# A change to a kernel

A Trainium2 kernel in Tile for eight cores. Each change is traced through the code before it is run; then its result is given, and at the end why.

## The inputs

From the reference program:

~~~python
kernel_name = 'mk_seq_postln_d1_jaxref_r4_0ffbc5'
_drawn_inputs = setup_float32
def setup_float32(seed: int=0):
    np.random.seed(seed)
    _w = jnp.asarray
    def _L0_attn_setup():
        import math
        import jax, jax.numpy as jnp
        import numpy as np
        NUM_HEAD = 16
        EMB = 512
        HEAD_DIM = EMB // NUM_HEAD
        B, T = (2, 512)
        def get_slopes(n):
            start = 2 ** (-2 ** (-(math.log2(n) - 3)))
            return np.array([start * start ** i for i in range(n)], dtype=np.float32)
        key = jax.random.key(0)
        ks = jax.random.split(key, 5)
        x = jax.random.normal(ks[0], (B, T, EMB), jnp.float32)
        def w(k, scale=0.02):
            return jax.random.normal(k, (EMB, EMB), jnp.float32) * scale
        return {'x': x, 'Wq': w(ks[1]), 'bq': jnp.zeros((EMB,), jnp.float32), 'Wk': w(ks[2]), 'bk': jnp.zeros((EMB,), jnp.float32), 'Wv': w(ks[3]), 'bv': jnp.zeros((EMB,), jnp.float32), 'Wo': w(ks[4], scale=0.02 / math.sqrt(24)), 'bo': jnp.zeros((EMB,), jnp.float32)}
    _L0_attn_in = _L0_attn_setup()
    def _L0_ffn_setup():
        import jax, jax.numpy as jnp
        import numpy as np
        D_MODEL = 512
        D_FF = 2048
        N_EXPERTS = 4
        B, S = (2, 512)
        key = jax.random.key(0)
        ks = jax.random.split(key, 6)
        scale = 0.02
        return {'hidden_states': jax.random.normal(ks[0], (B, S, D_MODEL), dtype=jnp.float32), 'Wr': jax.random.normal(ks[1], (D_MODEL, N_EXPERTS), dtype=jnp.float32) * scale, 'br': jnp.zeros((N_EXPERTS,), dtype=jnp.float32), 'Wg': jax.random.normal(ks[2], (N_EXPERTS, D_MODEL, D_FF), dtype=jnp.float32) * scale, 'Wu': jax.random.normal(ks[3], (N_EXPERTS, D_MODEL, D_FF), dtype=jnp.float32) * scale, 'Wd': jax.random.normal(ks[4], (N_EXPERTS, D_FF, D_MODEL), dtype=jnp.float32) * scale}
    _L0_ffn_in = _L0_ffn_setup()
    _d = {'L0_attn_x': _L0_attn_in['x'], 'L0_attn_Wq': _L0_attn_in['Wq'], 'L0_attn_bq': _L0_attn_in['bq'], 'L0_attn_Wk': _L0_attn_in['Wk'], 'L0_attn_bk': _L0_attn_in['bk'], 'L0_attn_Wv': _L0_attn_in['Wv'], 'L0_attn_bv': _L0_attn_in['bv'], 'L0_attn_Wo': _L0_attn_in['Wo'], 'L0_attn_bo': _L0_attn_in['bo'], 'L0_ffn_Wr': _L0_ffn_in['Wr'], 'L0_ffn_br': _L0_ffn_in['br'], 'L0_ffn_Wg': _L0_ffn_in['Wg'], 'L0_ffn_Wu': _L0_ffn_in['Wu'], 'L0_ffn_Wd': _L0_ffn_in['Wd']}
    _x0 = _d['L0_attn_x']
    _d['L0_attn_x'] = jax.random.normal(jax.random.fold_in(jax.random.key(0), 1), (4, 512, 512), dtype=_x0.dtype)
    del _x0
    return _d
def setup_float32(seed=0):
    import zlib
    import numpy as np
    out = dict(_drawn_inputs(seed))
    spreads = {'L0_attn_bq': (0.0, 0.8),
     'L0_attn_bk': (0.0, 0.8),
     'L0_attn_bv': (0.0, 0.8),
     'L0_attn_bo': (0.0, 0.1),
     'L0_ffn_br': (0.0, 0.394)}
    factors = {'L0_attn_Wq': 8.0, 'L0_attn_Wk': 8.0, 'L0_attn_Wv': 4.601, 'L0_attn_Wo': 3.733}
    for name, (base, spread) in spreads.items():
        noise = np.random.default_rng([zlib.crc32(name.encode()), seed]).standard_normal(out[name].shape)
        drawn = base * np.exp(spread * noise) if base else spread * noise
        out[name] = jnp.asarray(drawn.astype(out[name].dtype))
    for name, factor in factors.items():
        out[name] = (out[name] * factor).astype(out[name].dtype)
    return out
def setup_inputs():
    return {k: jnp.asarray(v).astype(jnp.bfloat16) for k, v in setup_float32(0).items()}
~~~

## The kernel

This version passes the check below.

~~~python
import math
import numpy as np
import ml_dtypes
import concourse.bass as bass
from concourse import mybir
from concourse.libnrt import (
    PhysicalAddress,
    get_dma_mask_from_physical,
    logical_to_physical_core_id,
)
from concourse.kernels.custom_comms.operand import DstId, remote_transfer
BF = mybir.dt.bfloat16
F32 = mybir.dt.float32
I32 = mybir.dt.int32
I16 = mybir.dt.int16
ALU = mybir.AluOpType
ACTF = mybir.ActivationFunctionType
AX = mybir.AxisListType
NEG = -1e30
FILL = (0, 0, 0, 0)
SLOPES = np.array([2.0 ** (-0.5 * (h + 1)) for h in range(16)], dtype=np.float32)
def input_shard_spec():
    return {
        "L0_attn_x": (("core_a", "core_b"), None, None),
        "L0_ffn_Wg": (None, None, "hbm"),
        "L0_ffn_Wu": (None, None, "hbm"),
        "L0_ffn_Wd": (None, "hbm", None),
    }
def _tile_of(c, t):
    return c if t == 0 else 3 - c
def _consts():
    base = np.zeros((2, 128, 768), np.float32)
    kaug = np.zeros((2, 128, 512), np.float32)
    p = np.arange(128)
    cm = np.zeros((2, 128, 256), np.float32)
    for c in range(2):
        order = [c, 1 - c, 3 - c, 2 + c]
        kpos = np.concatenate([t * 128 + p for t in order])
        for t, off, nk in ((0, 0, 256), (1, 256, 512)):
            q = _tile_of(c, t) * 128 + p
            k = kpos[:nk] if t == 0 else kpos.reshape(4, 128)[[0, 2, 1, 3]].reshape(-1)
            base[c, :, off : off + nk] = np.where(
                k[None, :] <= q[:, None], (k[None, :] - 256).astype(np.float32), NEG
            )
        ma = np.zeros(512)
        mb = np.zeros(512)
        if c == 0:
            ma[128:256] = NEG
        else:
            mb[384:512] = NEG
        for j in range(4):
            for r, v in enumerate((kpos - 256.0, np.ones(512), ma, mb)):
                kaug[c, 32 * j + r] = v
    tri = (p[:, None] < p[None, :]).astype(np.float32)
    e0 = np.zeros((128, 128))
    e0[0] = 1.0
    e01 = np.zeros((128, 128))
    e01[0:2] = 1.0
    offr = np.zeros((128, 8))
    offr[0] = np.tile([0.0, -512.0, 512.0, -1024.0], 2)
    offr[1] = np.tile([0.0, 1.0, 0.0, 1.0], 2)
    cst = np.concatenate([tri, np.ones((128, 128)), NEG * (p[:, None] > p[None, :]), e0, e01, offr], axis=1)
    fc = np.zeros((128, 64), np.float32)
    fc[:, 0:8] = np.tile([4.0, 3.0, 2.0, 1.0], 2)
    fc[:, 16:24] = np.tile([1.0, -1.0, 1.0, -1.0], 2)
    fc[:, 48] = -0.5
    for g in range(4):
        fc[:, 49 + g] = 1.0 / (math.sqrt(32.0) * SLOPES[4 * g + p // 32])
    fc[:, 24:32] = 128.0 * np.arange(8)[None, :] + p[:, None]
    iota = np.tile(np.arange(1024, dtype=np.int16)[None, :], (128, 1))
    b = ml_dtypes.bfloat16
    return base.astype(b), kaug.astype(b), cst.astype(b), fc, iota
def _phys(arm, r):
    return logical_to_physical_core_id(arm.logical - arm.logical % 8 + r, arm.node_id_4, trn_type="TRN2")
def _send(tcc, arm, jobs):
    transfers = []
    for r, mask, sem, src, dst in jobs:
        ph = _phys(arm, r)
        pa = PhysicalAddress.from_phys(ph)
        m = get_dma_mask_from_physical(arm.pa.phys, ph) & mask
        transfers.append(
            remote_transfer(
                dst_ids=[DstId(rid=pa.rid, pnc=pa.pnc)],
                dma_engine_mask=m,
                remote_sem=sem.sem,
                src=src,
                dst=dst,
            )
        )
    tcc.remote_dma_fused(transfers)
def kernel(tc, ins, outs):
    nc = tc.nc
    out = outs[0]
    x = ins["L0_attn_x"]
    Pool = mybir.EngineType.Pool
    ALL8 = [list(range(8))]
    d = {k.replace("L0_attn_", "").replace("L0_ffn_", ""): v for k, v in ins.items()}
    base_np, kaug_np, cst_np, fc_np, iota_np = _consts()
    base_d = nc.inline_tensor(base_np, name="c_base")
    kaug_d = nc.inline_tensor(kaug_np, name="c_kaug")
    ident_d = nc.inline_tensor(np.eye(128).astype(ml_dtypes.bfloat16), name="c_ident")
    cst_d = nc.inline_tensor(cst_np, name="c_cst")
    fc_d = nc.inline_tensor(fc_np, name="c_fc")
    iota_d = nc.inline_tensor(iota_np, name="c_iota")
    with tc.sbuf_pool(name="sb", bufs=1) as sb, tc.sbuf_pool(name="wk", bufs=2) as wk, tc.psum_pool(
        name="ps", bufs=1
    ) as ps, tc.manual_schedule(engines={mybir.EngineType.PE, mybir.EngineType.Activation, mybir.EngineType.DVE, mybir.EngineType.SP}):
        def S(shape, dt, name, tag=None):
            return sb.tile(shape, dt, name=name, tag=tag or name)
        rings = {}
        for tag, n in (("s", 2), ("t", 4), ("o", 2)):
            rings[tag] = [ps.tile([128, 512], F32, name=f"bank_{tag}{i}", tag=f"bank_{tag}{i}") for i in range(n)]
        def P(tag, dt=F32):
            bank = rings[tag].pop(0)
            rings[tag].append(bank)
            return bank if dt == F32 else bank[:].bitcast(BF)
        zt = S([128, 512], BF, "zt")
        nc.vector.memset(zt[:], 0.0)
        brow = S([128, 1032], BF, "brow")
        nc.vector.memset(brow[:], 0.0)
        def warm(n):
            for _ in range(n):
                bank = P("t")
                nc.tensor.matmul(bank[:], lhsT=zt[:, 0:128], rhs=zt[:], start=True, stop=True)
        for bank in rings["s"] + rings["o"] + rings["t"]:
            nc.tensor.matmul(bank[:], lhsT=zt[:, 0:128], rhs=zt[:], start=True, stop=True)
        ident_t = S([128, 128], BF, "ident")
        nc.scalar.dma_start(out=ident_t[:], in_=ident_d[:, :])
        ident = ident_t[:]
        wkk = S([128, 4, 512], BF, "wkk")
        nc.scalar.dma_start(out=wkk[:], in_=d["Wk"].rearrange("(k p) n -> p k n", p=128))
        wr = S([128, 4, 4], BF, "wr")
        pid_sp = nc.sync.partition_id()
        c = pid_sp % 2
        first_sp = pid_sp == 0
        xs = S([128, 2, 512], BF, "xs")
        for i, tl in enumerate((c, 3 - c)):
            nc.sync.dma_start(out=xs[:, i, :], in_=x[0, bass.ds(tl * 128, 128), :])
        bqk = S([128, 2, 4], BF, "bqk")
        nc.sync.dma_start(out=bqk[:, 1, :], in_=d["bk"].rearrange("(g p) -> p g", p=128))
        nc.sync.dma_start(out=bqk[:, 0, :], in_=d["bq"].rearrange("(g p) -> p g", p=128))
        fcs = S([128, 64], F32, "fcs")
        nc.scalar.dma_start(out=fcs[:], in_=fc_d[:, :])
        wq = S([128, 4, 512], BF, "wq")
        nc.sync.dma_start(out=wq[:], in_=d["Wq"].rearrange("(k p) n -> p k n", p=128))
        base = S([128, 768], BF, "base")
        nc.sync.dma_start(out=base[:], in_=base_d[bass.ds(c, 1), :, :].rearrange("o p n -> (o p) n"))
        wv = S([128, 4, 512], BF, "wv")
        cst = S([128, 648], BF, "cst")
        nc.gpsimd.dma_start(out=brow[0:1, 0:512], in_=d["bv"].rearrange("(o n) -> o n", o=1))
        qaugt = S([128, 4, 2, 128], BF, "qaugt")
        qaugm = [qaugt[:, g] for g in range(4)]
        kaug = S([128, 512], BF, "kaug")
        nc.gpsimd.dma_start(out=brow[0:1, 512:1024], in_=d["bo"].rearrange("(o n) -> o n", o=1))
        for i in range(2):
            nc.gpsimd.dma_start(
                out=brow[0:1, 1024 + 4 * i : 1028 + 4 * i], in_=d["br"].rearrange("(o n) -> o n", o=1)
            )
        KO = S([128, 4, 256], BF, "KO")
        KP = S([128, 4, 256], BF, "KP")
        XO = S([128, 2, 512], BF, "XO")
        gate = S([1, 64], BF, "gate")
        wo = S([128, 4, 512], BF, "wo")
        iota = S([128, 1024], I16, "iota")
        wg, wu, wd = [], [], []
        for e in range(4):
            wgu = S([128, 2, 4, 1024], BF, f"wgu{e}")
            wg.append(wgu[:, 0])
            wu.append(wgu[:, 1])
            wd.append(S([128, 8, 512], BF, f"wd{e}"))
        def load_gu(r, hf):
            for e in (2 * r, 2 * r + 1):
                for w, src in ((wg[e], d["Wg"]), (wu[e], d["Wu"])):
                    nc.sync.dma_start(
                        out=w[:, :, 512 * hf : 512 * hf + 512],
                        in_=src[e, :, 512 * hf : 512 * hf + 512].rearrange("(k p) n -> p k n", p=128),
                    )
        def load_d(r):
            for e in (2 * r, 2 * r + 1):
                nc.sync.dma_start(out=wd[e][:], in_=d["Wd"][e].rearrange("(f p) n -> p f n", p=128))
        def load_early():
            nc.sync.dma_start(out=gate[0:1, 0:32], in_=KO[0:1, 0, 0:32])
            nc.sync.dma_start(out=wv[:], in_=d["Wv"].rearrange("(k p) n -> p k n", p=128))
            nc.sync.dma_start(out=cst[:], in_=cst_d[:, :])
            nc.sync.dma_start(out=kaug[:], in_=kaug_d[bass.ds(c, 1), :, :].rearrange("o p n -> (o p) n"))
            nc.sync.dma_start(out=wr[:], in_=d["Wr"].rearrange("(k p) n -> p k n", p=128))
        def load_first():
            nc.sync.dma_start(out=gate[0:1, 0:32], in_=VP[0:1, 0, 0, 0:32])
            nc.sync.dma_start(out=wo[:], in_=d["Wo"].rearrange("(k p) n -> p k n", p=128))
            nc.sync.dma_start(out=iota[:], in_=iota_d[:, :])
            load_gu(0, 0)
            load_gu(1, 0)
            load_gu(0, 1)
        def load_second():
            nc.sync.dma_start(out=gate[0:1, 32:64], in_=XO[0:1, 0, 0:32])
            load_gu(1, 1)
            load_d(0)
            load_d(1)
        tri = cst[:, 0:128]
        ones = cst[:, 128:256]
        msk = cst[:, 256:384]
        e0 = cst[:, 384:512]
        e01 = cst[:, 512:640]
        offr = cst[:, 640:648]
        QTz = [S([128, 4, 256], BF, f"QTz{g}") for g in range(4)]
        for g in range(4):
            nc.vector.memset(QTz[g][:].rearrange("p j n -> p (j n)"), 0.0)
        nc.vector.memset(qaugt[:].rearrange("p g t n -> p (g t n)"), 0.0)
        nc.vector.memset(qaugt[:].rearrange("p g t (j n) -> p (g t j) n", n=32)[:, :, 0:1], 1.0)
        for t in range(2):
            nc.vector.memset(
                qaugt[:, :, t, :].rearrange("p g (j n) -> p g j n", n=32)[:, :, :, 2 + t : 3 + t], 1.0
            )
        bf32 = S([128, 2, 4], F32, "bf32")
        nc.vector.tensor_copy(out=bf32[:, 1, :], in_=bqk[:, 1, :])
        nc.vector.tensor_tensor(out=bf32[:, 0, :], in0=bqk[:, 0, :], in1=fcs[:, 49:53], op=ALU.mult)
        VO = S([128, 2, 16, 33], BF, "VO")
        VP = S([128, 2, 16, 33], BF, "VP")
        nc.vector.memset(VO[:, :, :, 32:33], 1.0)
        xT = S([128, 4, 256], BF, "xT")
        for half in range(2):
            pt = P("o", BF)
            for q in range(4):
                k, i = 2 * half + q // 2, q % 2
                nc.tensor.transpose(pt[:, 128 * q : 128 * q + 128], xs[:, i, 128 * k : 128 * k + 128], ident)
            dst = xT[:, 2 * half : 2 * half + 2, :].rearrange("p k n -> p (k n)")
            if half == 0:
                nc.scalar.copy(out=dst, in_=pt[:, 0:512])
            else:
                nc.vector.tensor_copy(out=dst, in_=pt[:, 0:512])
        QT = [S([128, 256], BF, f"QT{g}") for g in range(4)]
        def kblk(g, sl):
            return (KP if sl % 2 else KO)[:, g, 128 * (sl // 2) : 128 * (sl // 2) + 128]
        def vblk(sl, h):
            return (VP if sl % 2 else VO)[:, sl // 2, h, :]
        def kproj(g):
            pk = P("t")
            for k in range(4):
                nc.tensor.matmul(
                    pk[:, 0:256], lhsT=wkk[:, k, 128 * g : 128 * g + 128], rhs=xT[:, k, :], start=k == 0, stop=k == 3
                )
            if g != 1:
                nc.scalar.activation(
                    out=KO[:, g, :], in_=pk[:, 0:256], func=ACTF.Identity, bias=bf32[:, 1, g : g + 1], scale=1.0
                )
            else:
                nc.vector.tensor_scalar(
                    out=KO[:, g, :], in0=pk[:, 0:256], scalar1=bf32[:, 1, g : g + 1], scalar2=None, op0=ALU.add
                )
        def qproj(g):
            pq = P("t")
            for k in range(4):
                nc.tensor.matmul(
                    pq[:, 0:256], lhsT=wq[:, k, 128 * g : 128 * g + 128], rhs=xT[:, k, :], start=k == 0, stop=k == 3
                )
            qb = bf32[:, 0, g : g + 1]
            qs = fcs[:, 49 + g : 50 + g]
            if g == 0:
                nc.scalar.activation(
                    out=QTz[g][0:32, 0, :], in_=pq[0:32, 0:256], func=ACTF.Identity, bias=bf32[0:32, 0, g : g + 1],
                    scale=fcs[0:32, 49 + g : 50 + g],
                )
                nc.scalar.activation(out=QT[g][:], in_=pq[:, 0:256], func=ACTF.Identity, bias=qb, scale=qs)
                for j in range(1, 4):
                    r = slice(32 * j, 32 * j + 32)
                    (nc.vector if j == 1 else nc.gpsimd).tensor_copy(out=QTz[g][r, j, :], in_=QT[g][r, :])
            else:
                nc.scalar.activation(out=QT[g][:], in_=pq[:, 0:256], func=ACTF.Identity, bias=qb, scale=qs)
                for j in range(4):
                    r = slice(32 * j, 32 * j + 32)
                    nc.gpsimd.tensor_copy(out=QTz[g][r, j, :], in_=QT[g][r, :])
        def vproj(i):
            pv = P("t")
            for k in range(4):
                nc.tensor.matmul(
                    pv[:], lhsT=xT[:, k, 128 * i : 128 * i + 128], rhs=wv[:, k, :], start=k == 0, stop=False
                )
            nc.tensor.matmul(pv[:], lhsT=e0, rhs=brow[:, 0:512], start=False, stop=True)
            nc.scalar.copy(out=VO[:, i, :, 0:32], in_=pv[:].rearrange("p (h e) -> p h e", e=32))
        def smax(g, j, t):
            n, o = ((256, 0), (512, 256))[t]
            r = slice(32 * j, 32 * j + 32)
            pa = P("s")
            q = slice(128 * t, 128 * t + 128)
            m = n // 2
            lh = QTz[g][:, j, q]
            if FILL[g] and t == 0:
                nc.tensor.matmul(
                    pa[:, 0 : FILL[g]], lhsT=zt[:, 0:128], rhs=zt[:, 0 : FILL[g]], start=True, stop=True
                )
            for n2, kk in enumerate((KO, KP)):
                rh = kk[:, g, 0:m]
                nc.tensor.matmul(pa[:, m * n2 : m * n2 + m], lhsT=lh, rhs=rh, start=n2 == 0, stop=n2 == 1)
            junk = wk.tile([128, 512], BF, name="junk", tag="junk", bufs=4)
            nc.vector.tensor_tensor_reduce(
                out=junk[:, 0:n], in0=pa[:, 0:n], in1=base[:, o : o + n], scale=-1.0,
                scalar=3e38, op0=ALU.add, op1=ALU.min, accum_out=qaugm[g][:, t, 32 * j + 1 : 32 * j + 2],
            )
        qa = [None] * 4
        def augT(g, pt=None):
            pt = P("o", BF) if pt is None else pt[:].bitcast(BF)
            for t in range(2):
                nc.tensor.transpose(pt[:, 128 * t : 128 * t + 128], qaugm[g][:, t, :], ident)
            qa[g] = S([128, 256], BF, f"qa{g}")
            if g > 0:
                nc.vector.tensor_copy(out=qa[g][:], in_=pt[:, 0:256])
            else:
                nc.scalar.copy(out=qa[g][:], in_=pt[:, 0:256])
        EX = {}
        def expo_qk(g, u, banks, which, js=range(4)):
            w = 256 if u == 0 else 128
            qs = slice(256 - w, 256)
            for b2 in range(2):
                bl = 2 * u + b2
                kb = slice(128 * bl, 128 * bl + 128)
                pairs = {"q": (QT[g], kblk(g, bl)), "a": (qa[g], kaug[:, kb])}
                for n in which:
                    src, lh = pairs[n]
                    for j in js:
                        r = slice(32 * j, 32 * j + 32)
                        nc.tensor.matmul(
                            banks[j][:, w * b2 : w * b2 + w], lhsT=lh[r], rhs=src[r, qs],
                            start=(b2 == 0 and n == "q"), stop=False,
                        )
        def expo_end(g, u, banks, js=range(4)):
            for j in js:
                nc.tensor.matmul(banks[j][:, 0:128], lhsT=ident, rhs=msk, start=False, stop=True)
            for j in js:
                n = 512 if u == 0 else 256
                e = wk.tile([128, n], BF, name=f"e{u}", tag=f"e{u}", bufs=12 if u == 0 else 8)
                nc.scalar.activation(out=e[:], in_=banks[j][:, 0:n], func=ACTF.Exp, scale=float(SLOPES[4 * g + j]))
                EX[g, u, j] = e
        def expo2(g, u, jp):
            banks = {j: P("t") for j in (2 * jp, 2 * jp + 1)}
            expo_qk(g, u, banks, "qa", banks)
            expo_end(g, u, banks, list(banks))
        def expo(g, u, banks=None):
            banks = banks or [P("t") for _ in range(4)]
            expo_qk(g, u, banks, "qa")
            expo_end(g, u, banks)
        OT = S([128, 4, 2, 128], BF, "OT")
        ON = {}
        def pv(g, ts=(0, 1), po=None, norm=True):
            po = po or P("o")
            pov = po[:, 0:264].rearrange("p (t j e) -> p t j e", t=2, e=33)
            for j in range(4):
                h = 4 * g + j
                e0, e1 = EX[g, 0, j], EX[g, 1, j]
                parts = (
                    ((e0[:, 0:128], 0), (e0[:, 256:384], 1)),
                    ((e0[:, 128:256], 0), (e0[:, 384:512], 1), (e1[:, 0:128], 2), (e1[:, 128:256], 3)),
                )
                for t in ts:
                    for n, (lh, bl) in enumerate(parts[t]):
                        nc.tensor.matmul(
                            pov[:, t, j, :], lhsT=lh, rhs=vblk(bl, h), start=n == 0, stop=n == len(parts[t]) - 1
                        )
            if norm:
                pv_norm(g, ts, po)
        def pv_norm(g, ts, po):
            pov = po[:, 0:264].rearrange("p (t j e) -> p t j e", t=2, e=33)
            w = slice(ts[0], ts[-1] + 1)
            n = len(ts)
            rec = wk.tile([128, 2, 4, 1], F32, name="rec", tag="rec")
            nc.vector.reciprocal(out=rec[:, w], in_=pov[:, w, :, 32:33])
            on = wk.tile([128, 2, 4, 32], BF, name="on", tag="on")
            nc.vector.tensor_tensor(
                out=on[:, w], in0=pov[:, w, :, 0:32], in1=rec[:, w].to_broadcast([128, n, 4, 32]), op=ALU.mult
            )
            for t in ts:
                ON[g, t] = on
        def pvB(g, ts=(0, 1), pt=None):
            pt = P("o", BF) if pt is None else pt[:].bitcast(BF)
            for t in ts:
                nc.tensor.transpose(
                    pt[:, 128 * t : 128 * t + 128], ON[g, t][:, t].rearrange("p j e -> p (j e)"), ident
                )
            a, b = 128 * ts[0], 128 * ts[-1] + 128
            dst = OT[:, g].rearrange("p t n -> p (t n)")[:, a:b]
            if g in (0, 2) or ts[0]:
                nc.scalar.copy(out=dst, in_=pt[:, a:b])
            else:
                nc.vector.tensor_copy(out=dst, in_=pt[:, a:b])
        def inter(g, **others):
            for i in range(8):
                smax(g, i // 2, i % 2)
                for f in others.get(f"u{i}", ()):
                    f()
        L = lambda f, *a: (lambda: f(*a))
        s_all, t_all, o_all = list(rings["s"]), list(rings["t"]), list(rings["o"])
        rings["s"] = s_all + [o_all[1]]
        rings["o"] = [o_all[0]]
        t5 = []
        with tc.collective(
            replica_groups=ALL8, shared_outs=[KP[:], VP[:]], sems=3, alternate_barrier_sems=True
        ) as cc:
            def send_k(h2):
                hs = slice(2 * h2, 2 * h2 + 2)
                for arm in tc.SwitchCoreId([Pool], n=512):
                    rank = arm.logical % 8
                    _send(cc, arm, [(rank ^ 1, 0xFFFF, cc.sems[h2], KO[:, hs], KP[:, hs])])
            kproj(0)
            kproj(1)
            send_k(0)
            load_early()
            qproj(0)
            kproj(2)
            kproj(3)
            send_k(1)
            cc.wait_inc(cc.sems[0], 16, acquire=[KP[:, 0:2]])
            cc.wait_inc(cc.sems[1], 16, acquire=[KP[:, 2:4]])
            def send_v():
                for arm in tc.SwitchCoreId([Pool], n=512):
                    rank = arm.logical % 8
                    _send(cc, arm, [(rank ^ 1, 0xFFFF, cc.sems[2], VO[:], VP[:])])
                cc.wait_inc(cc.sems[2], 16, acquire=[VP[:]])
            inter(0, u1=[L(qproj, 1)], u4=[L(qproj, 2)], u6=[L(vproj, 0)])
            inter(
                1, u0=[L(vproj, 1), send_v], u2=[L(augT, 0), lambda: rings["t"].extend(t5)],
                u3=[L(expo, 0, 0)], u5=[L(qproj, 3)],
            )
        load_first()
        inter(2, u1=[L(expo, 0, 1)], u2=[L(augT, 1)], u5=[L(expo, 1, 0)], u6=[L(pv, 0)], u7=[L(pvB, 0)])
        inter(3, u1=[L(expo, 1, 1)], u2=[L(augT, 2)], u5=[L(expo, 2, 0)], u6=[lambda: pv(1, po=o_all[0], norm=False)])
        expo2(2, 1, 0)
        augT(3, o_all[1])
        pv_norm(1, (0, 1), o_all[0])
        expo2(2, 1, 1)
        t_all = list(rings["t"])
        rings["s"], rings["o"] = s_all, o_all
        s0, s1 = s_all
        o0, o1 = o_all
        t0, t1, t2, t3 = t_all
        b30 = [t0, s0, s1, o1]
        expo_qk(3, 0, b30, "q")
        expo_qk(3, 0, b30, "a")
        expo_end(3, 0, b30)
        pw = {0: o0, 1: o1}
        def wo_start(t):
            nc.tensor.matmul(pw[t][:], lhsT=e0, rhs=brow[:, 512:1024], start=True, stop=False)
            nc.tensor.matmul(pw[t][:], lhsT=ident, rhs=xs[:, t, :], start=False, stop=False)
        def wo_mm(t, *gs):
            for g in gs:
                nc.tensor.matmul(pw[t][:], lhsT=OT[:, g, t, :], rhs=wo[:, g, :], start=False, stop=g == 3)
        def lst(r):
            st = wk.tile([128, 6], F32, name="st", tag="st")
            nc.vector.bn_stats(out=st[:], in_=r)
            return st
        def lrs(st):
            mv = wk.tile([128, 2], F32, name="mv", tag="mv")
            rs = wk.tile([128, 2], F32, name="rs", tag="rs")
            nc.vector.bn_aggr(out=mv[:], in_=st[:])
            nc.vector.tensor_scalar(out=rs[:, 1:2], in0=mv[:, 1:2], scalar1=1e-5, scalar2=None, op0=ALU.add)
            nc.gpsimd.tensor_tensor(out=rs[:, 0:1], in0=rs[:, 1:2], in1=fcs[:, 48:49], op=ALU.pow)
            return mv, rs
        wo_start(0)
        wo_mm(0, 0)
        expo(3, 1, [t1, t2, t3, t0])
        pvB(1, pt=s1)
        pv(2, po=s0)
        wo_mm(0, 1)
        pv(3, (0,), po=t1)
        wo_start(1)
        pvB(2, pt=s1)
        pvB(3, (0,), pt=s0)
        pv(3, (1,), po=t2)
        wo_mm(1, 0)
        wo_mm(0, 2, 3)
        stA = lst(pw[0][:])
        wo_mm(1, 1)
        pvB(3, (1,), pt=t3)
        wo_mm(1, 2, 3)
        def lapply(dst, r, mv, rs):
            nc.vector.tensor_scalar(
                out=dst, in0=r, scalar1=mv[:, 0:1], scalar2=rs[:, 0:1], op0=ALU.subtract, op1=ALU.mult
            )
        def lapply_act(dst, r, mv, rs):
            nb = wk.tile([128, 1], F32, name="nb", tag="nb")
            nc.vector.scalar_tensor_tensor(
                out=nb[:], in0=mv[:, 0:1], scalar=-1.0, in1=rs[:, 0:1], op0=ALU.mult, op1=ALU.mult
            )
            nc.scalar.activation(out=dst, in_=r, func=ACTF.Identity, bias=nb[:], scale=rs[:, 0:1])
        first_act = nc.scalar.partition_id() == 0
        x1 = S([128, 2, 512], BF, "x1")
        mrA = lrs(stA)
        stB = lst(pw[1][:])
        warm(8)
        mx = S([128, 4, 1], F32, "mx")
        nmx = S([128, 2, 1], F32, "nmx")
        sc = S([128, 4, 4], F32, "sc")
        sm = S([128, 4, 1], F32, "sm")
        oh = S([128, 4, 4], F32, "oh")
        ohs = S([128, 4, 4], BF, "ohs")
        pj = S([128, 4, 4], F32, "pj")
        ps_ = S([128, 4, 1], F32, "ps_")
        ex = S([128, 2, 4], F32, "ex")
        tw = S([128, 2, 1], F32, "tw")
        cnt = S([1, 4], I32, "cnt")
        Pm = [S([128, 4, 512], BF, f"Pm{r}") for r in range(2)]
        XT = S([128, 4, 4, 128], BF, "XT", "wq")
        XPs = [x1[:, 0, :], x1[:, 1, :], XO[:, 0, :], XO[:, 1, :]]
        pl = P("o")
        pr = P("o")
        def ra(i, act):
            pt = P("t", BF)
            for k in range(4):
                nc.tensor.transpose(pt[:, 128 * k : 128 * k + 128], XPs[i][:, 128 * k : 128 * k + 128], ident)
            dst = XT[:, i].rearrange("p k n -> p (k n)")
            if act:
                nc.scalar.copy(out=dst, in_=pt[:, 0:512])
            else:
                nc.vector.tensor_copy(out=dst, in_=pt[:, 0:512])
        def rl(i):
            o = pl[:, 4 * i : 4 * i + 4]
            nc.tensor.matmul(o, lhsT=e0, rhs=brow[:, 1024:1028], start=True, stop=False)
            for k in range(4):
                nc.tensor.matmul(o, lhsT=XT[:, i, k, :], rhs=wr[:, k, :], start=False, stop=k == 3)
        def rd(i):
            nc.vector.tensor_tensor_reduce(
                out=pj[:, i, :], in0=pr[:, 4 * i : 4 * i + 4], in1=oh[:, i, :], scale=1.0, scalar=0.0,
                op0=ALU.mult, op1=ALU.add, accum_out=ps_[:, i],
            )
        def rb(*ii):
            plv = pl[:, 0:16].rearrange("p (i e) -> p i e", e=4)
            w = slice(ii[0], ii[-1] + 1)
            n = len(ii)
            nc.vector.tensor_reduce(out=mx[:, w], in_=plv[:, w], axis=AX.X, op=ALU.max)
            for i in ii:
                nc.vector.scalar_tensor_tensor(
                    out=sc[:, i, :], in0=plv[:, i, :], scalar=mx[:, i], in1=fcs[:, 0:4], op0=ALU.is_equal, op1=ALU.mult
                )
            nc.vector.tensor_reduce(out=sm[:, w], in_=sc[:, w], axis=AX.X, op=ALU.max)
            nc.vector.tensor_tensor(
                out=ohs[:, w], in0=sc[:, w], in1=sm[:, w].to_broadcast([128, n, 4]), op=ALU.is_equal
            )
            if ii[0]:
                for i in range(2):
                    rd(i)
        def rb2(*ii):
            for i in ii:
                nc.vector.scalar_tensor_tensor(
                    out=oh[:, i, :], in0=sc[:, i, :], scalar=sm[:, i], in1=fcs[:, 16:20], op0=ALU.is_equal, op1=ALU.mult
                )
            for i in ii:
                if i < 2:
                    nc.vector.tensor_scalar(out=nmx[:, i], in0=mx[:, i], scalar1=-1.0, scalar2=None, op0=ALU.mult)
        def rc(i):
            o = pr[:, 4 * i : 4 * i + 4]
            nc.tensor.matmul(o, lhsT=e01, rhs=offr[:, 0:4], start=True, stop=False)
            for i2 in range(i):
                nc.tensor.matmul(o, lhsT=ones, rhs=ohs[:, i2, :], start=False, stop=False)
            nc.tensor.matmul(o, lhsT=tri, rhs=ohs[:, i, :], start=False, stop=True)
        def rp(i, r):
            nc.vector.tensor_scalar(
                out=Pm[r][:, i, :], in0=iota[:, 512 * r : 512 * r + 512], scalar1=ps_[:, i], scalar2=None,
                op0=ALU.is_equal,
            )
        with tc.collective(replica_groups=ALL8, shared_outs=[XO[:]], sems=2, alternate_barrier_sems=True) as cc:
            def send_x1(t):
                for arm in tc.SwitchCoreId([Pool], n=512):
                    rank = arm.logical % 8
                    _send(cc, arm, [(rank ^ 1, 0xFFFF, cc.sems[t], x1[:, t], XO[:, t])])
            lapply_act(x1[:, 0, :], pw[0][:], *mrA)
            send_x1(0)
            mrB = lrs(stB)
            lapply(x1[:, 1, :], pw[1][:], *mrB)
            send_x1(1)
            for t in range(2):
                cc.wait_inc(cc.sems[t], 16, acquire=[XO[:, t]])
        ra(0, True)
        warm(2)
        ra(1, False)
        warm(1)
        ra(2, True)
        rl(0)
        rl(1)
        rb(0, 1)
        rb2(0, 1)
        ra(3, True)
        warm(1)
        rl(2)
        rc(0)
        rc(1)
        rl(3)
        load_second()
        rb(2, 3)
        for i in range(2):
            nc.scalar.activation(
                out=ex[:, i, :], in_=pl[:, 4 * i : 4 * i + 4], func=ACTF.Exp, bias=nmx[:, i], accum_out=tw[:, i]
            )
        dum = S([128, 1], F32, "dum")
        nc.scalar.activation(out=dum[:], in_=fcs[:, 48:49], func=ACTF.Silu)
        warm(4)
        pc = P("t")
        for i in range(4):
            nc.tensor.matmul(pc[:, 0:4], lhsT=ones, rhs=ohs[:, i, :], start=i == 0, stop=i == 3)
        rc(2)
        rc(3)
        rp(0, 0)
        nc.vector.tensor_scalar(out=cnt[:], in0=pc[0:1, 0:4], scalar1=1.0, scalar2=None, op0=ALU.max)
        rb2(2, 3)
        for i in range(2, 4):
            rd(i)
        for i in range(1, 4):
            rp(i, 0)
        nb4 = S([128, 8], F32, "nb4")
        nc.vector.tensor_copy(out=nb4[:, 0:4], in_=pc[:, 0:4])
        for i in range(4):
            rp(i, 1)
        warm(3)
        srs = {}
        one = nc.tensor.to_reg(1)
        neg = nc.tensor.to_reg(-1)
        def load_counts(*es):
            ns = [
                nc.values_load(
                    cnt[0:1, e : e + 1], engines=(mybir.EngineType.PE,), min_val=1, max_val=512,
                    skip_runtime_bounds_check_because="a count of at most 512 tokens, clamped to at least 1",
                )
                for e in es
            ]
            for e in es:
                srs[e] = nc.tensor.shape_register(e)
            nc.tensor.move_shape(
                [srs[e] for e in es], [[(one if e % 2 == 0 else neg, n)] for e, n in zip(es, ns)]
            )
        def view(ap, e):
            v = ap[:, 0:512] if e % 2 == 0 else ap[:, 511::-1]
            return v.shape_from_register(srs[e])
        PTt = [S([128, 2, 512], BF, f"PT{b}", f"QTz{b}") for b in range(2)]
        PT = [PTt[b // 2][:, b % 2, :] for b in range(4)]
        Xs = [[S([128, 512], BF, f"Xs{r}{k}", None) for k in range(4)] for r in range(2)]
        Y = [[None] * 4, [None] * 4]
        H = [[None] * 8, [None] * 8]
        def permute(r):
            for k in range(4):
                px = P("s" if k < 2 else "o")
                for e in (2 * r, 2 * r + 1):
                    for i in range(4):
                        nc.tensor.matmul(
                            view(px, e),
                            lhsT=XPs[i][:, 128 * k : 128 * k + 128],
                            rhs=view(Pm[r][:, i, :], e),
                            start=i == 0,
                            stop=i == 3,
                        )
                if k % 2 == 0:
                    nc.scalar.copy(out=Xs[r][k][:], in_=px[:])
                else:
                    nc.vector.tensor_copy(out=Xs[r][k][:], in_=px[:])
        posr = S([128, 512], I16, "posr")
        def pos_rows():
            pz = P("o")
            for i in range(4):
                for n, part in enumerate((psh, psl)):
                    nc.tensor.matmul(
                        pz[:, 128 * i : 128 * i + 128], lhsT=part[:, i].to_broadcast([128, 128]), rhs=ident,
                        start=n == 0, stop=n == 1,
                    )
            nc.vector.tensor_copy(out=posr[:], in_=pz[:])
        def ptrans(n):
            nc.vector.tensor_scalar(
                out=PT[n], in0=posr[:], scalar1=fcs[:, 24 + n : 25 + n], scalar2=None, op0=ALU.is_equal
            )
        def gu(r, f):
            pg = P("s")
            pu = P("t")
            for e in (2 * r, 2 * r + 1):
                for pp, w in ((pg, wg[e]), (pu, wu[e])):
                    for k in range(4):
                        nc.tensor.matmul(
                            view(pp, e), lhsT=w[:, k, 128 * f : 128 * f + 128], rhs=view(Xs[r][k], e),
                            start=k == 0, stop=k == 3,
                        )
            sg = wk.tile([128, 512], BF, name="sg", tag="sg")
            nc.scalar.activation(out=sg[:], in_=pg[:], func=ACTF.Silu)
            H[r][f] = wk.tile([128, 512], BF, name="H", tag=f"e{1 - r}", bufs=12 if r else 8)
            nc.vector.tensor_tensor(out=H[r][f][:], in0=pu[:], in1=sg[:], op=ALU.mult)
        Y1 = [S([128, 1536], BF, f"Y1{q}", ("wgu1", "wgu2", "wgu3", "wq")[q]) for q in range(4)]
        def down(r, q, py):
            for e in (2 * r, 2 * r + 1):
                for f in range(8):
                    nc.tensor.matmul(
                        view(py, e), lhsT=wd[e][:, f, 128 * q : 128 * q + 128], rhs=view(H[r][f], e),
                        start=f == 0, stop=f == 7,
                    )
            if r:
                nc.scalar.copy(
                    out=Y1[q][:, bass.ds(shift, 1024)].rearrange("p (n c) -> p n c", n=2),
                    in_=py[:].rearrange("p (n c) -> p n c", n=1).to_broadcast([128, 2, 512]),
                )
            elif q:
                merge(q, py)
        def merge(q, py):
            nc.vector.copy_predicated(out=Y1[q][:, 512:1024], mask=mgap[:, 0, :], data=py[:])
        def gap_masks():
            nc.vector.tensor_scalar(
                out=mgap[:, 0, :], in0=iota[:, 0:512], scalar1=nb4[:, 0:1], scalar2=None, op0=ALU.is_ge
            )
            nc.vector.scalar_tensor_tensor(
                out=mgap[:, 1, :], in0=iota[:, 0:512], scalar=nb4[:, 7:8], in1=mgap[:, 0, :],
                op0=ALU.is_lt, op1=ALU.mult,
            )
            nc.vector.tensor_scalar(
                out=mgap[:, 0, :], in0=mgap[:, 1, :], scalar1=-1.0, scalar2=1.0, op0=ALU.mult, op1=ALU.add
            )
        xh = S([128, 2, 512], BF, "xh", "QTz2")
        xl = S([128, 2, 512], BF, "xl", "QTz3")
        def scale_x1():
            for t in range(2):
                nc.vector.tensor_scalar(
                    out=xh[:, t], in0=x1[:, t], scalar1=tw[:, t], scalar2=None, op0=ALU.mult
                )
                nc.vector.scalar_tensor_tensor(
                    out=xl[:, t], in0=x1[:, t], scalar=tw[:, t], in1=xh[:, t], op0=ALU.mult, op1=ALU.subtract
                )
        def ytr(pt, b, qs):
            for q in qs:
                nc.tensor.transpose(
                    pt[:, 128 * q : 128 * q + 128], Y1[q][:, 512 + 128 * b : 640 + 128 * b], ident
                )
        load_counts(0, 1, 2, 3)
        permute(0)
        permute(1)
        sh = S([1, 1], I32, "sh")
        pos2 = S([128, 4, 1], F32, "pos2")
        psh = S([128, 4, 1], BF, "psh")
        psl = S([128, 4, 1], BF, "psl")
        mgap = S([128, 2, 512], I16, "mgap", "wkk")
        nc.vector.tensor_tensor(out=nb4[:, 4:5], in0=nb4[:, 0:1], in1=nb4[:, 3:4], op=ALU.add)
        nc.vector.tensor_scalar(out=nb4[:, 7:8], in0=nb4[:, 1:2], scalar1=-1.0, scalar2=512.0, op0=ALU.mult, op1=ALU.add)
        nc.vector.tensor_scalar(out=nb4[:, 5:6], in0=nb4[:, 4:5], scalar1=-512.0, scalar2=None, op0=ALU.add)
        nc.vector.tensor_scalar(out=nb4[:, 6:7], in0=nb4[:, 4:5], scalar1=-1024.0, scalar2=None, op0=ALU.add)
        nc.vector.tensor_copy(out=sh[:], in_=nb4[0:1, 4:5])
        nc.vector.scalar_tensor_tensor(
            out=pos2[:], in0=ohs[:, :, 2:3], scalar=nb4[:, 5:6], in1=ps_[:], op0=ALU.mult, op1=ALU.add
        )
        nc.vector.scalar_tensor_tensor(
            out=pos2[:], in0=ohs[:, :, 3:4], scalar=nb4[:, 6:7], in1=pos2[:], op0=ALU.mult, op1=ALU.add
        )
        eps2 = S([128, 2, 1], F32, "eps2")
        nc.vector.scalar_tensor_tensor(out=eps2[:], in0=tw[:], scalar=1e-5, in1=tw[:], op0=ALU.mult, op1=ALU.mult)
        nc.vector.tensor_copy(out=psh[:], in_=pos2[:])
        nc.vector.tensor_tensor(out=psl[:], in0=pos2[:], in1=psh[:], op=ALU.subtract)
        for f2 in range(0, 8, 2):
            for r in range(2):
                for f in (f2, f2 + 1):
                    gu(r, f)
                    if r and f % 2:
                        if f == 1:
                            pos_rows()
                            gap_masks()
                        if f == 3:
                            scale_x1()
                        ptrans(f // 2)
        nc.scalar.activation(out=dum[:], in_=fcs[:, 24:25], func=ACTF.Sqrt)
        shift = nc.values_load(
            sh[0:1, 0:1], engines=(mybir.EngineType.Activation, mybir.EngineType.DVE), min_val=0, max_val=512,
            skip_runtime_bounds_check_because="a sum of two counts of at most 512 tokens together",
        )
        Z = S([128, 2, 4, 2, 512], BF, "Z", "wgu0")
        nc.gpsimd.memset(Z[:].rearrange("p a b i n -> p (a b i n)").bitcast(F32), 0.0)
        banks = [o0, o1, t0, t1]
        for n, (r, q) in enumerate(((0, 0), (1, 0), (1, 1), (0, 1), (1, 2), (1, 3), (0, 2))):
            down(r, q, banks[n % 4])
            if n == 1:
                merge(0, o0)
        YSm = S([128, 4, 256], BF, "YSm", "Pm0")
        YSl = [S([128, 2, 256], BF, f"YSl{n}", f"PT{2 + n}x") for n in range(2)]
        pa = [bank[:].bitcast(BF) for bank in (s0, s1, t2, t3)]
        up = {2: o0, 0: s0, 3: s1, 1: t1}
        pl2 = [bank[:].bitcast(BF) for bank in (o1, t0)]
        def resid(i):
            for n, part in enumerate((xh, xl)):
                nc.tensor.matmul(up[i][:], lhsT=ident, rhs=part[:, i], start=n == 0, stop=False)
        down(0, 3, t1)
        for b in range(4):
            ytr(pa[b], b, range(2))
            nc.scalar.copy(out=YSm[:, b, :], in_=pa[b][:, 0:256])
        def late(q):
            for b in range(4):
                o = 256 * (b % 2) + 128 * (q - 2)
                nc.tensor.transpose(
                    pl2[b // 2][:, o : o + 128], Y1[q][:, 512 + 128 * b : 640 + 128 * b], ident
                )
        late(2)
        ysend = S([128, 2, 512], BF, "ysend", "xs")
        R = S([128, 2, 512], BF, "R", "wv")
        fin = S([128, 2, 512], BF, "fin")
        def unperm_m(i, bs=range(4)):
            for b in bs:
                nc.tensor.matmul(
                    up[i][:, 0:256], lhsT=PT[b][:, 128 * i : 128 * i + 128], rhs=YSm[:, b, :],
                    start=b == 0 and i >= 2, stop=False,
                )
        def unperm_q(i):
            for b in range(4):
                nc.tensor.matmul(
                    up[i][:, 256:512], lhsT=PT[b][:, 128 * i : 128 * i + 128], rhs=YSl[b // 2][:, b % 2, :],
                    start=False, stop=b == 3 and i >= 2,
                )
            if i == 2:
                nc.scalar.copy(out=ysend[:, 0, :], in_=up[i][:])
            if i == 3:
                nc.vector.tensor_copy(out=ysend[:, 1, :], in_=up[i][:])
        unperm_m(2, (0, 1))
        late(3)
        nc.vector.tensor_copy(out=YSl[0][:].rearrange("p b n -> p (b n)"), in_=pl2[0][:, 0:512])
        nc.scalar.copy(out=YSl[1][:].rearrange("p b n -> p (b n)"), in_=pl2[1][:, 0:512])
        unperm_m(2, (2, 3))
        resid(0)
        with tc.collective(replica_groups=ALL8, shared_outs=[R[:], Z[:]], sems=10, alternate_barrier_sems=True) as cc:
            sd = [S([128, 1], F32, f"sd{t}") for t in range(2)]
            mvs = [S([128, 2], F32, f"mv{t}") for t in range(2)]
            def ln2a(t):
                st = lst(up[t][:])
                nc.vector.bn_aggr(out=mvs[t][:], in_=st[:])
                nc.scalar.activation(out=sd[t][:], in_=mvs[t][:, 1:2], func=ACTF.Sqrt, bias=eps2[:, t])
            def ln2b(t):
                rs = wk.tile([128, 1], F32, name="rs2", tag="rs2")
                nc.vector.reciprocal(out=rs[:], in_=sd[t][:])
                lapply(fin[:, t, :], up[t][:], mvs[t], rs)
            def send_r(t):
                for arm in tc.SwitchCoreId([Pool], n=512):
                    rank = arm.logical % 8
                    _send(cc, arm, [(rank ^ 1, 0xFFFF, cc.sems[t], ysend[:, t], R[:, t])])
            def recv_r(t):
                cc.wait_inc(cc.sems[t], 16, acquire=[R[:, t]])
                nc.tensor.matmul(up[t][:], lhsT=ident, rhs=R[:, t], start=False, stop=True)
            unperm_q(2)
            send_r(0)
            unperm_m(0)
            unperm_q(0)
            unperm_m(3, (0, 1))
            recv_r(0)
            ln2a(0)
            unperm_m(3, (2, 3))
            unperm_q(3)
            send_r(1)
            resid(1)
            unperm_m(1)
            unperm_q(1)
            recv_r(1)
            def send_z(t):
                for arm in tc.SwitchCoreId([Pool], n=512):
                    rank = arm.logical % 8
                    b, c_ = rank // 2, rank % 2
                    dst = Z[:, t, b, c_ if t == 0 else 1 - c_, :]
                    if rank:
                        _send(cc, arm, [(0, 0xFFFF, cc.sems[2 + 4 * t + b], fin[:, t], dst)])
            def wait_z(t):
                for arm in tc.SwitchCoreId([Pool], n=512):
                    if arm.logical % 8 == 0:
                        for b in range(4):
                            cc.wait_inc(cc.sems[2 + 4 * t + b], 32 if b == 1 else 16, acquire=[Z[:, t, b]])
            def out_own(t):
                r = 384 * t
                nc.sync.dma_start(out=out[0, r : r + 128, :], in_=fin[:, t, :], cond=first_sp)
            def outs_z(t):
                for b in (0, 2, 3, 1):
                    eng, first = ((nc.sync, first_sp), (nc.scalar, first_act))[b in (1, 2)]
                    if b == 0:
                        eng.dma_start(out=out[0, 128 + 128 * t : 256 + 128 * t, :], in_=Z[:, t, 0, 1 - t], cond=first)
                        continue
                    eng.dma_start(
                        out=out[b, 256 * t : 256 * t + 256, :].rearrange("(i p) n -> p i n", p=128),
                        in_=Z[:, t, b],
                        cond=first,
                    )
            ln2b(0)
            out_own(0)
            send_z(0)
            ln2a(1)
            ln2b(1)
            wait_z(0)
            outs_z(0)
            send_z(1)
            out_own(1)
            wait_z(1)
        outs_z(1)
~~~

## The check

Each version is built for the chip and then run in the instruction-level simulator with its race detector on. The run must end, and the outputs must be finite and agree with the reference within bounds. A version can fail by a data race, a semaphore race, a deadlock, NaN or inf, wrong values, a read of memory that it has not written, or a refusal by the build. The simulator fills memory that was never written with NaN and refuses most reads of bytes that still belong to an earlier tile. Tile gives a tile its slot at its first write; tiles of one tag take their slots in the order in which the code first writes them, while other ready work may be reordered; a deadlock over slots is found when the kernel is built.

## Change 1, to the kernel above

~~~diff
--- before.py
+++ after.py
@@ -323,8 +323,13 @@
                             start=(b2 == 0 and n == "q"), stop=False,
                         )
         def expo_end(g, u, banks, js=range(4)):
-            for j in js:
-                nc.tensor.matmul(banks[j][:, 0:128], lhsT=ident, rhs=msk, start=False, stop=True)
+            for i in range(4):
+                for j in js:
+                    b = 32 * ((i + j) % 4)
+                    nc.tensor.matmul(
+                        banks[j][:, 0 : b + 32], lhsT=ident[b : b + 32], rhs=msk[b : b + 32, 0 : b + 32],
+                        start=False, stop=i == 3,
+                    )
             for j in js:
                 n = 512 if u == 0 else 256
                 e = wk.tile([128, n], BF, name=f"e{u}", tag=f"e{u}", bufs=12 if u == 0 else 8)
~~~

### Trace

1. The diff has one hunk, in `expo_end`. One K=128 matmul per bank (`lhsT=ident, rhs=msk`, columns 0:128) becomes four K=32 matmuls with `b = 32 * ((i + j) % 4)`, `lhsT=ident[b : b + 32]`, `rhs=msk[b : b + 32, 0 : b + 32]`, output `banks[j][:, 0 : b + 32]`. It touches the score banks, `ident` and `cst`. No tag, semaphore or SBUF size changes.

2. Is the mask still complete? `msk` is `NEG * (p[:, None] > p[None, :])`. Row p is nonzero only for n < p. For rows 96..127 the columns are 0:128, for rows 0..31 they are 0:32, and every nonzero n is below b+32. The product with `ident[b:b+32]` puts row p on output partition p and exact zeros on the other partitions. For any j, (i+j)%4 over i=0..3 visits each block once. The sum equals the old mask, and NEG is finite, so 0*NEG is 0. The values close.

3. Are the operands legal? Both start at 0, 32, 64 or 96, K=32, M=128, N at most 128, one bank of output. `expo_qk` already slices `lh[r]` and `src[r, qs]` at these starts. `ident_t` is loaded by its DMA, and `cst` by `load_early()` ahead of the first `expo`. Legal and written.

4. Are the accumulation bits right? In `expo_qk`, `start=(b2 == 0 and n == "q")` occurs at the first write of each bank, and columns 0:128 are written then. All new matmuls use `start=False`, so they add. `stop=i == 3` falls on the last one in each bank; the narrower ones leave other columns alone. No group is cleared.

5. Which row tiles write one bank? Before, `expo_qk` wrote `banks[j]` with rows `32*j` only, for both "q" and "a". The closing K=128 matmul occupied all row groups. Now bank 0 takes rows 0, 32, 64, 96 in turn, and the others take rotations. The Trainium skill (PSUM page) states that different row tiles may not access the same bank at the same time, that software must synchronize them, and that such writes raise a collision or give wrong sums. Tile gives two TensorE instructions queue order only, which does not suffice across row tiles. Does the rotation keep them apart?

6. Four banks, in columns of streaming time. i=0: row 0 takes 0-32, row 1 takes 0-64, row 2 takes 0-96, row 3 takes 0-128, on banks 0..3. i=1: bank 0 on row 1 at 64, bank 1 on row 2 at 96, bank 2 on row 3 at 128, bank 3 on row 0 no earlier than 128, since starts are in order. i=2: bank 0 on row 2 at 192, bank 1 on row 3 at 256, bank 2 on row 0 no earlier than 256, just when its row 3 write ends. i=3: bank 0 on row 3 at 384, bank 1 on row 0 at 384. Under this ideal model the streams only touch end to end. No semaphore enforces it; drain margins are nil.

7. Two banks: `expo2(2, 1, 0)` has js 0, 1. Bank 0 uses rows 0, 1, 2, 3 and bank 1 uses rows 1, 2, 3, 0. Each next row group of bank 0 is still held by the partner bank, so the starts fall at 0, 64, 160, 288; again they touch end to end.

8. `expo2(2, 1, 1)` has js 2, 3. i=0: bank j=2 on row 2 (0-96), bank j=3 on row 3 (0-128). i=1: bank 2 on row 3, 128 columns, at 128-256; bank 3 on row 0, 32 columns, at 128-160. i=2: bank 2 on row 0, 32 columns. Row 0 frees at 160, while row 3 is still streaming into that same bank until 256. Both name all 128 output partitions, so every quadrant is shared. Does anything order them? Between them stands only one matmul to the other bank, with no wait. In-order starts and ends do not stop tiles from overlapping. This pair is an unordered access to one bank by two row tiles.

9. Do the consumers stay ordered? The `ACTF.Exp` activation reads after the last accumulating matmul, and matmuls complete in program order. `warm`, `pv` and transposes use full-height operands, so they add no further row-tile pair beyond the mask. The e0/e1 tiles and their `bufs` are unchanged.

10. Weighing: arithmetic, legality and accumulation close. The open fault is the row-tile pair in one bank, plainest in `expo2(2, 1, 1)` between i=1 and i=2 of j=2, with the same hazard at zero margin elsewhere. The forecast is a PSUM bank conflict reported as a race; passing remains possible if the rotation is judged sufficient or row tiles are taken as serial.

Verdict before the run: it fails with a data race (chance of passing: 24 in 100).

### Result

The version failed with a data race.

~~~text
concourse.bass_interp.WorkerRaceCondition: Worker process crashed during simulation: 1 (exit code 1), 2 (exit code 1), 3 (exit code 1), 4 (exit code 1), 5 (exit code 1), 6 (exit code 1), 7 (exit code 1), 8 (exit code 1)
Worker 1 raised bass_rust.PsumBankConflict: PSUM bank conflict (core 0): PE WRITE(bank_t1_108) and the earlier PE WRITE(bank_t1_108) both use PSUM bank 3, partitions 0-31, and nothing orders them: the earlier instruction is PE instruction #194 and engine PE is only synchronized with PE instructions through #156. PSUM collision: two Tensor Engine matmuls from different row tiles (stationary operands at SBUF partitions 0 and 32, tiling mode 32x128) write the same PSUM bank quadrant (partitions 0-127 and 0-127) without ordering. The PE array runs different row tiles of one tiling mode concurrentl [cut]
Prior Instruction I-1878 :  PE Matmult out=[dt.float32@bank_t1_108_set:[[512, 128], [1, 32]]] in=[dt.bfloat16@cst_145_set+256:[[648, 32], [1, 32]], dt.bfloat16@ident_125_set:[[128, 32], [1, 128]]] start_tensor_calc=False stop_tensor_calc=False tile_size=(32, 128) tile_position=(0, 0) ldweights=False  layer=timed_kernel
Current Instruction I-1882 :  PE Matmult out=[dt.float32@bank_t1_108_set:[[512, 128], [1, 64]]] in=[dt.bfloat16@cst_145_set+20992:[[648, 32], [1, 64]], dt.bfloat16@ident_125_set+4096:[[128, 32], [1, 128]]] start_tensor_calc=False stop_tensor_calc=False tile_size=(32, 128) tile_position=(32, 0) ldweights=False  layer=timed_kernel
Prior Instruction Traceback:
File "kernel.py", line 423, in kernel
inter(
File "kernel.py", line 393, in inter
f()
File "kernel.py", line 394, in <lambda>
L = lambda f, *a: (lambda: f(*a))
File "kernel.py", line 345, in expo
~~~

## Trying a fix

Step 5 found this fault. In `expo(0, 0)`, I-1878 writes `bank_t1_108` from row tile 0, I-1882 from row tile 32, unordered beyond #156. Row tile `32 * j` must carry all four blocks of bank j, so both operands need copies there, selected by column windows.

~~~diff
--- before.py
+++ after.py
@@ -60,5 +60,7 @@
     offr[0] = np.tile([0.0, -512.0, 512.0, -1024.0], 2)
     offr[1] = np.tile([0.0, 1.0, 0.0, 1.0], 2)
-    cst = np.concatenate([tri, np.ones((128, 128)), NEG * (p[:, None] > p[None, :]), e0, e01, offr], axis=1)
+    mw = NEG * (p[:, None] % 32 + 96 > p[None, :])
+    iw = (np.arange(224)[None, :] == p[:, None] % 32 + 96).astype(np.float32)
+    cst = np.concatenate([tri, np.ones((128, 128)), mw, e0, e01, offr, iw], axis=1)
     fc = np.zeros((128, 64), np.float32)
     fc[:, 0:8] = np.tile([4.0, 3.0, 2.0, 1.0], 2)
@@ -147,5 +149,5 @@
         nc.sync.dma_start(out=base[:], in_=base_d[bass.ds(c, 1), :, :].rearrange("o p n -> (o p) n"))
         wv = S([128, 4, 512], BF, "wv")
-        cst = S([128, 648], BF, "cst")
+        cst = S([128, 872], BF, "cst")
         nc.gpsimd.dma_start(out=brow[0:1, 0:512], in_=d["bv"].rearrange("(o n) -> o n", o=1))
         qaugt = S([128, 4, 2, 128], BF, "qaugt")
@@ -203,4 +205,5 @@
         e01 = cst[:, 512:640]
         offr = cst[:, 640:648]
+        idw = cst[:, 648:872]
         QTz = [S([128, 4, 256], BF, f"QTz{g}") for g in range(4)]
         for g in range(4):
@@ -328,5 +331,6 @@
                     b = 32 * ((i + j) % 4)
                     nc.tensor.matmul(
-                        banks[j][:, 0 : b + 32], lhsT=ident[b : b + 32], rhs=msk[b : b + 32, 0 : b + 32],
+                        banks[j][:, 0 : b + 32], lhsT=idw[32 * j : 32 * j + 32, 96 - b : 224 - b],
+                        rhs=msk[32 * j : 32 * j + 32, 96 - b : 128],
                         start=False, stop=i == 3,
                     )
~~~

Bank j is now written only from row tile `32 * j`, as in `expo_qk`. Row r of a window lands on output partition b + r and masks columns below b + r, so the four windows give the old triangle. Reuse of a bank by another j follows its `Exp` read. `cst` grows by 448 bytes per partition, and an estimate near 202 KiB leaves room. The main doubts are that space total and ordering hidden behind the first conflict. Chance of passing: 87 in 100.

The patched version passed the check.

The run confirms that one row tile per bank clears the conflict and that `cst` still fits; it was not run on a chip, and the 202 KiB estimate stays unmeasured. This is a cure. It keeps the split triangular mask and gives up the rotation over row groups and 448 bytes per partition. "must carry all four blocks" is too strong: the earlier full-height close was also accepted. No other printed place needs mending.

## Why change 1 failed

The deciding rule is on the Trainium skill's PSUM page: different row tiles may not write one bank quadrant at once, and software must synchronize them. Queue order was all that stood between the two named writes, and the message reports it as no order. Before the change, `expo_qk` gave `banks[j]` only rows `32*j`, and the one closing matmul was full height, occupying every row group.

A chip is exposed too: the page reports error 1004 for such writes at four or more fp32 columns. Whether this named pair overlaps in time was not run.

The trace in hindsight. The forecast was right, by the right cause; step 5 decided it. Step 6 is false for bank 0 in "the streams only touch end to end" and in "drain margins are nil": by its own figures bank 0 is idle from 32 to 64, from 128 to 192, and from 288 to 384, though bank 2's streams do touch at 256. Step 7's "again they touch end to end" holds for bank 1 and is false for bank 0, which streams 0-32, 64-128, 160-256, then from 288, with gaps of 32. Step 8's overlap at 160 recounts correctly, but the pair reported is earlier, in `expo(0, 0)`. The timings of steps 6 to 8 rest on an idealised model. The result settles step 10's doubt for the check: neither rotation nor a gap counts as order. The patched version shows that the split itself was sound once each bank kept one row tile.

To carry over. When a full-height matmul into PSUM is split along K into pieces on smaller row tiles of one tiling mode, check that every piece writing one bank quadrant uses the same row tile or has a real wait or an explicit drain between; rotating row groups across banks gives no order.
